# A change to a kernel

A Trainium2 kernel in raw Bass. Each change is traced through the code before it is run; then its result is given, and at the end why.

## The inputs

From the reference program:

~~~python
kernel_name = 'mk_prb_d4_jaxref_r8_78a222'
~~~

The reference program's inputs, by name, type and shape:

~~~text
L0_attn_x: float32 [2, 1024, 128]
L0_attn_Wq: float32 [128, 128]
L0_attn_bq: float32 [128]
L0_attn_Wdown: float32 [128, 32]
L0_attn_bdown: float32 [32]
L0_attn_Wup: float32 [32, 256]
L0_attn_bup: float32 [256]
L0_attn_Wout: float32 [128, 128]
L0_attn_bout: float32 [128]
L0_ffn_Ws: float32 [128, 8]
L0_ffn_bs: float32 [8]
L0_ffn_Wg: float32 [8, 128, 344]
L0_ffn_Wu: float32 [8, 128, 344]
L0_ffn_Wd: float32 [8, 344, 128]
L1_attn_W_in: float32 [128, 512]
L1_attn_conv_k: float32 [4, 128, 256]
L1_attn_conv_b: float32 [256]
L1_attn_W_x: float32 [256, 96]
L1_attn_W_dt: float32 [64, 256]
L1_attn_b_dt: float32 [256]
L1_attn_A_log: float32 [256, 16]
L1_attn_D: float32 [256]
L1_attn_W_out: float32 [256, 128]
L1_ffn_Wg: float32 [128, 16]
L1_ffn_w1: float32 [16, 128, 512]
L1_ffn_w2: float32 [16, 512, 128]
L2_attn_W_qkv: float32 [128, 384]
L2_attn_b_qkv: float32 [384]
L2_attn_W_proj: float32 [128, 128]
L2_attn_b_proj: float32 [128]
L2_ffn_gate_w: float32 [32, 128]
L2_ffn_w1: float32 [32, 128, 96]
L2_ffn_w3: float32 [32, 128, 96]
L2_ffn_w2: float32 [32, 96, 128]
L2_ffn_e_bias: float32 [32]
L3_attn_w_q: float32 [128, 1024]
L3_attn_w_k: float32 [128, 1024]
L3_attn_w_v: float32 [128, 1024]
L3_attn_w_o: float32 [1024, 128]
L3_ffn_hasher_w: float32 [32, 128]
L3_ffn_keys: float32 [32, 32]
L3_ffn_values_down: float32 [32, 128, 32]
L3_ffn_values_up: float32 [32, 32, 128]
L3_ffn_scale: float32 [1]
~~~

## The kernel

This version passes the check below. Parts that the changes do not touch are left out, as marked.

~~~python
from contextlib import ExitStack
import numpy as np
import concourse.bass as bass
from concourse import mybir
F32 = mybir.dt.float32
BF16 = mybir.dt.bfloat16
U32 = mybir.dt.uint32
ALU = mybir.AluOpType
ACT = mybir.ActivationFunctionType
AX = mybir.AxisListType
P = 128
D = 128
# ... lines 13 to 16 left out
CH = 512
# ... lines 18 to 22 left out
    def __init__(self, sem, base=0):
        self.sem, self.base, self.n = sem, base, 0
# ... lines 25 to 39 left out
    s.sb = lambda name, shape, dt=F32: s.ctx.enter_context(nc.sbuf_tensor(name + tag, shape, dt))
    def sem(name):
        handle = s.ctx.enter_context(nc.semaphore(name + tag))
        if g is not None:
            g.used.append(handle)
        return handle
    s.sem = sem
# ... lines 47 to 58 left out
def setup(nc, g, A):
    s = open_scope(nc, g)
    with s.ctx:
# ... lines 62 to 65 left out
        def _(sp):
            sp.dma_start(g.x[:], A["x"].rearrange("(i p) d -> p i d", p=P)).then_inc(loaded, 16)
            sp.dma_start(g.ident[:], A["ident"]).then_inc(loaded, 16)
# ... lines 69 to 89 left out
        def _(dve):
            dve.wait_ge(loaded, 32)
            nc.vector.tensor_copy(g.identb[:], g.ident[:]).then_inc(copied, 1)
            dve.wait_ge(copied, 1)
def residual_norm(nc, g, first, last):
    s = open_scope(nc, g)
    ps = g.ps
    with s.ctx:
# ... lines 98 to 111 left out
        def _(pe):
            if not first:
                for q in range(4):
                    for k in range(4):
                        i = 4 * q + k
                        mm = nc.tensor.transpose(ps[:, q, k * P:(k + 1) * P], g.branchT[:, i * P:(i + 1) * P], g.ident[:])
                    mm.then_inc(turned, 1)
            if not last:
                for q in range(4):
                    pe.wait_ge(normed, q + 1)
                    for k in range(4):
                        i = 4 * q + k
                        mm = nc.tensor.transpose(ps[:, 4 + q, k * P:(k + 1) * P], xn[:, i, :], g.ident[:])
# ... lines 125 to 158 left out
        def _(act):
# ... lines 160 to 163 left out
            for q in range(1, 4, 2):
                act.wait_ge(xturned, q + 1)
                nc.scalar.copy(g.xnT[:, q * CH:(q + 1) * CH], ps[:, 4 + q, :]).then_inc(xcopied, 1)
# ... lines 167 to 177 left out
def mixing_weights(s, W):
# ... lines 179 to 183 left out
    def load(sp):
        for n, t in m.tiles.items():
            sp.dma_start(t[:], W[n]).then_inc(m.loaded, 16)
    m.load = load
    return m
def head_mixing(nc, g, s, weights, first, late):
    QB, KB, OB = 6, 7, 5
    ps = g.ps
# ... lines 192 to 264 left out
    def turn(pe, t):
# ... lines 266 to 268 left out
        nc.tensor.transpose(ps[:, OB, 0:P], norm[:, t % 2, :], g.ident[:]).then_inc(turned, 1)
# ... lines 270 to 280 left out
    def copy_turned(act, t):
        act.wait_ge(turned, t + 1)
        nc.scalar.copy(oT[:, t % 2, :], ps[:, OB, 0:P]).then_inc(tcopied, 1)
# ... lines 284 to 381 left out
def stage_heads(sp, nc, qk, Q, K, n, landed):
    b, h0 = n // 4, (n % 4) * 4
    for dst, which, terms in ((Q, 0, SPLIT_Q), (K, 1, SPLIT_K)):
        src = qk[which].rearrange("s (h j) n -> s j h n", j=HD)
        for t, part in enumerate(terms):
            sp.dma_start(dst[HD * t:HD * (t + 1), :, :],
                         src[part][:, bass.ds(h0, 4), bass.ds(b * T, T)]).then_inc(landed, 16)
def project_and_route(nc, g, qk, Vp, Q, K, landed, r, experts, top, qscale, table):
    s = open_scope(nc, g)
    ps = g.ps
    E, KC = experts, top
# ... lines 393 to 395 left out
    with s.ctx:
# ... lines 397 to 423 left out
        before = s.sb("before", [P, E])
        owner = s.sb("owner", [P, 1])
# ... lines 426 to 474 left out
        def _(pe):
# ... lines 476 to 499 left out
            nc.tensor.matmul(ps[0:1, OWNER, 0:P], owner[:], g.ident[:], start=True, stop=True).then_inc(oturned, 1)
        @block.scalar
        def _(act):
            def chunk(c):
                for j in range(2):
# ... lines 505 to 507 left out
                    nc.scalar.copy(parts[:, c % 2, j, 0, :], whole[:, j, :]).then_inc(hi_done, 1)
                for j in range(2):
                    act.wait_ge(rest_done, c * 2 + (j + 1))
                    nc.scalar.copy(parts[:, c % 2, j, 1, :], rest[:, j, :]).then_inc(mid_done, 1)
# ... lines 512 to 516 left out
            nc.scalar.copy(r.owner[:], ps[0:1, OWNER, 0:P]).then_inc(ocopied, 1)
            act.wait_ge(ocopied, 1)
        @block.vector
        def _(dve):
# ... lines 521 to 596 left out
            then(nc.vector.tensor_reduce(owner[:], before[:], AX.X, ALU.add))
            nc.vector.tensor_scalar(owner[:], owner[:], float(E - 1), None, ALU.min).then_inc(owned, 1)
# ... lines 599 to 612 left out
def column_softmax_attention(nc, g, qk, Vp, Q, K, landed, outT, part, transfer, ahead):
    s = open_scope(nc, g)
    ps = g.ps
    AV = 6
    UN = KT * QUAD
    RING = 3
    GROUPS = 3
    PR = GROUPS * QUAD
    with s.ctx:
# ... lines 622 to 677 left out
        def _(pe):
            def scores(n, u):
# ... lines 680 to 684 left out
                bank = 2 * (u % RING)
                for half in range(2):
# ... lines 687 to 690 left out
                    mm = nc.tensor.matmul(ps[:, bank + half, a % CH:CH], K[e][:, h, jt * P:(jt + 1) * P], Q[e][:, h, a:b],
                                          start=True, stop=not diag)
                    if diag:
                        a = jt % 4 * P
                        mm = nc.tensor.matmul(ps[:, bank + half, a:a + P], g.identb[:], maskb[:], start=False, stop=True)
# ... lines 696 to 721 left out
        def _(act):
            def exp(n, u):
# ... lines 724 to 728 left out
                bank = 2 * (u % RING)
                src = ps[:, bank:bank + 2, :].rearrange("p b n -> p (b n)")[:, jt * P:T]
                nc.scalar.activation(probs[:, u % PR, jt * P:T], src, ACT.Exp, bias=negmax[:, u % PR:u % PR + 1],
                                     accum_out=total[:, u % PR:u % PR + 1]).then_inc(ex, 1)
            def step(n, more):
# ... lines 734 to 739 left out
                nc.scalar.copy(outT[:, h, b * T:(b + 1) * T], ps[:, AV:AV + 2, :].rearrange("p b n -> p (b n)")).then_inc(oc, 1)
# ... lines 741 to 747 left out
        def _(dve):
# ... lines 749 to 753 left out
            def largest(n, u):
# ... lines 755 to 758 left out
                bank = 2 * (u % RING)
                src = ps[:, bank:bank + 2, :].rearrange("p b n -> p (b n)")[:, jt * P:T]
# ... lines 761 to 776 left out
def route(nc, g, combT, experts, top, prefetch, meanwhile=None):
    s = open_scope(nc, g)
    ps = g.ps
    E = experts
    with s.ctx:
# ... lines 782 to 830 left out
        def _(act):
            for c in range(NCH):
                act.wait_ge(hashed, c + 1)
                nc.scalar.copy(hT[:, c * CH:(c + 1) * CH], ps[0:32, 1 + c, :]).then_inc(hcopied, 1)
# ... lines 835 to 839 left out
            for c in range(NCH):
                act.wait_ge(turned, c + 1)
                nc.scalar.copy(combT[0:3 * E, c * CH:(c + 1) * CH], ps[0:3 * E, 4 + c, :]).then_inc(copied, 1)
# ... lines 843 to 887 left out
def gated_experts(nc, g, W, experts, hidden, top, kind, gated=True, add=False, add_xn=False, beside=None, meanwhile=None):
    units = experts * hidden
    FT = -(-units // P)
    s = open_scope(nc, g)
    ps = g.ps
    GB, UB, CB, OB = 0, 2, 4, 5
    with s.ctx:
        combT = s.sb("combT", [P, NT], BF16)
        wg = s.sb("wg", [P, FT, P])
        wu = s.sb("wu", [P, FT, P]) if gated else None
        wd = s.sb("wd", [P, FT, P])
        sel = s.sb("sel", [P, FT, P], BF16)
        PIECE = 4
        pieces = -(-FT // PIECE)
        loaded = [s.sem(f"ge_loaded{k}") for k in range(pieces)]
        todo = [("wg", wg), ("wd", wd), ("sel", sel)] + ([("wu", wu)] if gated else [])
        def load_weights(sp):
            for k in range(pieces):
                a, b = k * PIECE, min((k + 1) * PIECE, FT)
                for n, t in todo:
                    sp.dma_start(t[:, a:b, :], W[n][:, a:b, :]).then_inc(loaded[k], 16)
        route(nc, g, combT, experts, top, load_weights, meanwhile)
        act_g = s.sb("act_g", [P, 2, CH])
        gu = s.sb("gu", [P, 2, CH])
        hid = s.sb("hid", [P, 2, CH])
        up = s.sem("ge_up")
        silud = s.sem("ge_silu")
        gud = s.sem("ge_gu")
        hidd = s.sem("ge_hidden")
        down = s.sem("ge_down")
        stored = s.sem("ge_out_copied")
        summed = s.sem("ge_out_summed")
        side = beside(nc, g, s, W) if beside else None
# ... lines 921 to 935 left out
        def _(pe):
            if side:
                pe.wait_ge(side.loaded, side.all_loaded)
            with pe.Fori(0, NCH) as c:
                where = bass.ds(c * CH, CH)
                n = c * FT
                def down_proj(f):
# ... lines 943 to 945 left out
                    nc.tensor.matmul(ps[:, OB, :], wd[:, f, :], hid[:, f % 2, :], start=(f == 0), stop=(f == FT - 1)).then_inc(down, 1)
                for f in range(FT):
# ... lines 948 to 953 left out
                    nc.tensor.matmul(ps[:, GB + f % 2, :], wg[:, f, :], g.xnT[:, where], start=True, stop=True).then_inc(up, 1)
                    if gated:
                        nc.tensor.matmul(ps[:, UB + f % 2, :], wu[:, f, :], g.xnT[:, where], start=True, stop=True)
                    pe.wait_ge(hidd, n + f)
                    nc.tensor.matmul(ps[:, CB, :], sel[:, f, :], combT[:, where], start=True, stop=True).then_inc(up, 1)
# ... lines 959 to 962 left out
                down_proj(FT - 1)
        @block.scalar
        def _(act):
            if side:
                act.wait_ge(side.loaded, side.all_loaded)
            with act.Fori(0, NCH) as c:
                n = c * FT
                for f in range(FT):
                    if side:
                        along(act, side.scalar, c, f, False)
                    act.wait_ge(up, n * 2 + (2 * f + 1))
                    act.wait_ge(gud if gated else hidd, n + (f - 1) if f >= 2 else n)
                    nc.scalar.activation(act_g[:, f % 2, :], ps[:, GB + f % 2, :], ACT.Silu).then_inc(silud, 1)
# ... lines 976 to 978 left out
        def _(dve):
            if side:
                dve.wait_ge(side.loaded, side.all_loaded)
            with dve.Fori(0, NCH) as c:
                n = c * FT
                where = bass.ds(c * CH, CH)
                for f in range(FT):
                    if side:
                        along(dve, side.vector, c, f, False)
                    dve.wait_ge(up, n * 2 + (2 * f + 2))
                    dve.wait_ge(silud, n + (f + 1))
                    if f >= 2:
                        dve.wait_ge(down, n + (f - 1))
                    if gated:
                        nc.vector.tensor_tensor(gu[:, f % 2, :], act_g[:, f % 2, :], ps[:, UB + f % 2, :], ALU.mult).then_inc(gud, 1)
                        dve.wait_ge(gud, n + (f + 1))
                    nc.vector.tensor_tensor(hid[:, f % 2, :], (gu if gated else act_g)[:, f % 2, :], ps[:, CB, :],
# ... lines 996 to 998 left out
                dve.wait_ge(down, n + FT)
# ... lines 1000 to 1015 left out
ES, CAP, FH = 16, P, 512
FS = FH // P
DUMP = ES * CAP
def scan_inputs(nc, g, W, t, r, dispatch, b_rows):
    s = open_scope(nc, g)
    ps = g.ps
    XS, RES, CV, DTB, BCB = 0, 2, 4, 6, 7
    TE = TILES * ES
    with s.ctx:
# ... lines 1025 to 1139 left out
        def _(act):
# ... lines 1141 to 1143 left out
            for c in range(NCH):
                here = slice(c * CH, (c + 1) * CH)
                act.wait_ge(resd, c + 1)
                nc.scalar.activation(t.sres[:, :, here], ps[:, RES:RES + G, :], ACT.Silu).then_inc(resc, 1)
                act.wait_ge(cvd, c + 1)
                nc.scalar.activation(t.uT[:, 0, here], ps[:, CV, :], ACT.Silu, bias=convb[:, 0:1])
                nc.scalar.activation(t.uT[:, 1, here], ps[:, CV + 1, :], ACT.Silu, bias=convb[:, 1:2]).then_inc(cvc, 1)
# ... lines 1151 to 1153 left out
                nc.scalar.copy(dtraw[:, 0, :], ps[0:DTR, DTB, :]).then_inc(dtc, 1)
# ... lines 1155 to 1157 left out
                nc.scalar.copy(brow[:, c % 2, :], ps[0:NS, BCB, :]).then_inc(bcopied, 1)
        @block.gpsimd
        def _(pool):
# ... lines 1161 to 1164 left out
            for i in range(TILES):
                nc.gpsimd.indirect_dma_start(dispatch, bass.IndirectOffsetOnAxis(ap=r.scatter[:, i:i + 1], axis=0),
# ... lines 1167 to 1240 left out
def state_scan(nc, g, W, t, r, b_rows, expert_out):
    s = open_scope(nc, g)
    ps = g.ps
    CB, DB, Y = 0, 2, 4
    RING = 4
    wide = lambda bank: ps[:, bank:bank + 2, :].rearrange("p b n -> p (b n)")
    with s.ctx:
# ... lines 1248 to 1280 left out
        def _(pe):
# ... lines 1282 to 1284 left out
            def spread_state(b, m):
                n = m + b * NS
                pe.wait_ge(readd, n * G + G)
                for half in range(2):
                    mm = nc.tensor.matmul(ps[:, CB + half, :], t.seln[:, bass.ds(m + NS, 1), :].rearrange("k a p -> k (a p)"),
                                          t.bc[:, b * T + half * CH:b * T + (half + 1) * CH], start=True, stop=True)
                mm.then_inc(spread, 1)
            def sum_state(m, e, k):
                pe.wait_ge(readd, m * G + (G + k + 1))
                for half in range(2):
                    mm = nc.tensor.matmul(ps[:, Y + 2 * k + half, :], g.ident[:], read[:, e, k, half * CH:(half + 1) * CH],
# ... lines 1296 to 1322 left out
        def _(act):
# ... lines 1324 to 1329 left out
            for c in range(NCH):
                act.wait_ge(outd, c + 1)
                nc.scalar.copy(g.branchT[:, c * CH:(c + 1) * CH], ps[:, CB + c % 2, :]).then_inc(outc, 1)
            act.wait_ge(outc, NCH)
        @block.gpsimd
        def _(pool):
            for b in range(B):
# ... lines 1337 to 1343 left out
                for i in range(b * TILES // B, (b + 1) * TILES // B):
                    nc.gpsimd.indirect_dma_start(back[:, i, :], None, expert_out,
                                                 bass.IndirectOffsetOnAxis(ap=r.gather[:, i:i + 1], axis=0)).then_inc(got, 16)
# ... lines 1347 to 1380 left out
def scan_and_experts(nc, g, W, dispatch, expert_out, b_rows):
    s = open_scope(nc, g)
    t, r = Tensors(), Tensors()
    with s.ctx:
# ... lines 1385 to 1398 left out
        scan_inputs(nc, g, W, t, r, dispatch, b_rows)
        switch_experts(nc, g, W, t, dispatch, expert_out)
        state_scan(nc, g, W, t, r, b_rows, expert_out)
def switch_experts(nc, g, W, t, dispatch, expert_out):
    s = open_scope(nc, g)
    ps = g.ps
    HB, OB, TB = 0, 2, 4
# ... lines 1406 to 1409 left out
    with s.ctx:
        rows = t.rows
        rowsT = s.sb("rowsT", [P, ES * CAP])
# ... lines 1413 to 1428 left out
        def _(sp):
            for e in range(SLOTS):
                sp.dma_start(w1[:, e, :], W["w1"][e]).then_inc(wl[e], 16)
                sp.dma_start(w2[:, e], W["w2"][e]).then_inc(wl[e], 16)
            def store(n, e):
                sp.wait_ge(oc, n + 1)
                sp.dma_start(expert_out[bass.ds(n * CAP, CAP), :], eo[:, e % 2, :]).then_inc(os_[e % 2], 16)
            with sp.Fori(0, ES // SLOTS - 1) as i:
                for e in range(SLOTS):
                    sp.wait_ge(od, i * SLOTS + (e + 1))
                    nxt = bass.ds(i * SLOTS + (e + SLOTS), 1)
                    sp.dma_start(w1[:, e, :], W["w1"][nxt].rearrange("a p f -> p (a f)")).then_inc(wl[e], 16)
                    sp.dma_start(w2[:, e], W["w2"][nxt].rearrange("a p f m -> p (a f) m")).then_inc(wl[e], 16)
# ... lines 1442 to 1449 left out
        def _(pe):
            pe.wait_ge(rowsl, 16)
            for q in range(4):
                for k in range(4):
                    mm = nc.tensor.transpose(ps[:, TB + q, k * P:(k + 1) * P], rows[:, 4 * q + k, :], g.ident[:])
                mm.then_inc(turned, 1)
            pe.wait_ge(tcopied, 4)
            with pe.Fori(0, ES // SLOTS) as i:
                for pair in range(0, SLOTS, 2):
                    for e in range(2):
# ... lines 1460 to 1462 left out
                        for f in range(FS):
                            mm = nc.tensor.matmul(ps[:, HB + e, f * CAP:(f + 1) * CAP], w1[:, slot, f * P:(f + 1) * P],
                                                  rowsT[:, bass.ds((i * SLOTS + slot) * CAP, CAP)], start=True, stop=True)
# ... lines 1466 to 1494 left out
        def _(dve):
            for q in range(4):
                dve.wait_ge(turned, q + 1)
                nc.vector.tensor_copy(rowsT[:, q * CH:(q + 1) * CH], ps[:, TB + q, :]).then_inc(tcopied, 1)
# ... lines 1499 to 1529 left out
def dilated_attention(nc, g, W, outT):
    s = open_scope(nc, g)
    ps = g.ps
    PB, TB, OB = 2, 4, 6
    WIDE = 3 * P
    UN = 2 * KT
    with s.ctx:
        w = s.sb("w3", [P, 3, P])
        mask = s.sb("mask3", [P, KT, WIDE])
# ... lines 1539 to 1543 left out
        masked = [s.sb(f"masked{h}", [P, WIDE]) for h in range(2)]
        probs = [[s.sb(f"probs3_{k}{h}", [P, WIDE]) for h in range(2)] for k in range(2)]
# ... lines 1546 to 1551 left out
        wloaded = s.sem("da_weights")
# ... lines 1553 to 1581 left out
        def _(sp):
# ... lines 1583 to 1590 left out
            sp.dma_start(w[:], W["wqkv"][0]).then_inc(wloaded, 16)
            sp.dma_start(mask[:], W["mask"]).then_inc(const, 16)
            regroup(0, 0)
            for hp in range(PAIRS):
                if hp < PAIRS - 1:
                    sp.wait_ge(projected, hp * 2 * NPROJ + 2 * NPROJ)
                    sp.dma_start(w[:], W["wqkv"][hp + 1]).then_inc(wloaded, 16)
# ... lines 1598 to 1600 left out
            sp.wait_ge(wloaded, 16 * PAIRS)
# ... lines 1602 to 1605 left out
        def _(pe):
            def project(n, b, j, bank):
                which, c = PROJ[j]
                if j == 0:
                    pe.wait_ge(wloaded, (n // B) * 16 + 16)
                if which in "qk":
                    a = b * T + c * CH
                    mm = nc.tensor.matmul(ps[:, bank, :], w[:, "qk".index(which), :], xr[:, a:a + CH], start=True, stop=True)
                else:
                    for k in range(4):
                        rows = xr[:, b * T + (4 * c + k) * P:b * T + (4 * c + k + 1) * P]
                        mm = nc.tensor.matmul(ps[:, bank, k * P:(k + 1) * P], rows, w[:, 2, :], start=True, stop=True)
# ... lines 1618 to 1636 left out
            def turn(n, b, qt, h):
# ... lines 1638 to 1641 left out
                for k in range(width(qt) // P):
                    bank, at = (TB, 0) if k == 0 else (TB + 1, k - 1)
                    mm = nc.tensor.transpose(ps[:, bank, at * P:(at + 1) * P], probs[qt % 2][h][:, k * P:(k + 1) * P], g.ident[:])
# ... lines 1645 to 1694 left out
        def _(act):
            def copy_projected(n, b, j, bank):
# ... lines 1697 to 1699 left out
                if which == "q":
                    nc.scalar.activation(Q[b][:, c * CH:(c + 1) * CH], ps[:, bank, :], ACT.Copy,
                                         scale=-HEAD3 ** -0.5).then_inc(copied, 1)
                elif which == "v":
                    nc.scalar.copy(V[b][:, 4 * c:4 * c + 4, :], ps[:, bank, :].rearrange("p (k d) -> p k d", d=P)).then_inc(copied, 1)
# ... lines 1705 to 1711 left out
            def copy_turned(n, b, qt, h):
# ... lines 1713 to 1716 left out
                nc.scalar.copy(farT[h][:, c0:c1, :, qt, :], src).then_inc(ev_act, 1)
            def copy_out(n, b, half):
                act.wait_ge(av, n * KT + 4 * (half + 1))
                dst = outT[:, bass.ds(n // B, 1), b * T + half * CH:b * T + (half + 1) * CH].rearrange("p a n -> p (a n)")
                nc.scalar.copy(dst, ps[:, OB + half, :]).then_inc(oc, 1)
# ... lines 1722 to 1757 left out
        def _(dve):
            def copy_projected(n, b, j, bank):
# ... lines 1760 to 1762 left out
                nc.vector.tensor_copy(K[b][:, c * CH:(c + 1) * CH], ps[:, bank, :]).then_inc(copied, 1)
# ... lines 1764 to 1822 left out
def route_to_slots(nc, g, layer, r, experts, top, blocks, dispatch, prefetch):
    s = open_scope(nc, g)
    ps = g.ps
    E, K = experts, top
    FILL = 1024
    MOST = NT // P
    with s.ctx:
# ... lines 1830 to 1853 left out
        before = s.sb("before", [P, E])
        owner = s.sb("owner", [P, 1])
# ... lines 1856 to 1866 left out
        def _(sp):
            sp.wait_ge(zeroed, 1)
            table = dispatch[0:blocks * P, :].rearrange("(p i) d -> p (i d)", p=P)
            for a in range(0, blocks * D, FILL):
                sp.dma_start(table[:, a:a + FILL], zero_rows[:]).then_inc(r.cleared, 16)
            prefetch(sp)
            sp.wait_ge(r.cleared, 16 * (blocks * D // FILL))
# ... lines 1874 to 1877 left out
        def _(pe):
# ... lines 1879 to 1887 left out
            nc.tensor.matmul(ps[0:1, 3, 0:P], owner[:], g.ident[:], start=True, stop=True).then_inc(turned, 1)
        @block.scalar
        def _(act):
# ... lines 1891 to 1893 left out
            nc.scalar.copy(r.owner[:], ps[0:1, 3, 0:P]).then_inc(activ, 1)
            act.wait_ge(activ, 2)
        @block.vector
        def _(dve):
# ... lines 1898 to 1940 left out
            then(nc.vector.tensor_reduce(owner[:], before[:], AX.X, ALU.add))
            nc.vector.tensor_scalar(owner[:], owner[:], float(E - 1), None, ALU.min).then_inc(owned, 1)
# ... lines 1943 to 1951 left out
def block_experts(nc, g, r, w, wd, hidden, experts, blocks, dispatch, results):
    s = open_scope(nc, g)
    ps = g.ps
    XT, GU, AT, YB = 0, 1, 3, 4
    QUADS, SLOTS = blocks // 4, 4
    with s.ctx:
        xb = s.sb("xb", [P, SLOTS, 4, D])
        xT = s.sb("xT", [P, 4 * P])
        act_g = s.sb("act_g", [P, 4, hidden])
        a = s.sb("a", [P, 4, hidden])
        aT = s.sb("aT", [hidden, 4 * P])
# ... lines 1963 to 1966 left out
        up = s.sem("be_up")
        silud = s.sem("be_silu")
        ad = s.sem("be_hidden")
        aturned = s.sem("be_hidden_turned")
        acopied = s.sem("be_hidden_turned_copied")
        down = s.sem("be_down")
        ycopied = s.sem("be_out_copied")
        ystored = [s.sem(f"be_out_stored{e}") for e in range(2)]
        scaled = s.sb("scaled", [P, r.same.shape[1], TILES, experts])
# ... lines 1976 to 1978 left out
        gu = ps[:, GU:GU + 2, 0:4 * hidden].rearrange("p b (k w) -> p b k w", w=2 * hidden)
# ... lines 1980 to 1994 left out
        def _(pe):
            def turn_rows(n):
# ... lines 1997 to 1999 left out
                for k in range(4):
                    mm = nc.tensor.transpose(ps[:, XT, k * P:(k + 1) * P], xb[:, n % SLOTS, k], g.ident[:])
                mm.then_inc(turned, 1)
            owners = {}
            def load_owners(n):
                owners[n] = nc.values_load_multi_w_load_instructions(r.owner[0:1, 4 * n:4 * n + 4], engines=[mybir.EngineType.PE],
                                                                     min_val=0, max_val=experts - 1)[1]
            def up_proj(n):
                pe.wait_ge(tcopied, n + 1)
                if n:
                    pe.wait_ge(ad, n)
                for k in range(4):
                    e = owners[n][k]
                    mm = nc.tensor.matmul(ps[:, GU + k // 2, k % 2 * 2 * hidden:(k % 2 + 1) * 2 * hidden], xT[:, k * P:(k + 1) * P],
                                          w[:, :, bass.ds(e * hidden, hidden)], start=True, stop=True)
                mm.then_inc(up, 1)
            def turn_hidden(n):
                pe.wait_ge(ad, n + 1)
                if n:
                    pe.wait_ge(acopied, n)
                for k in range(4):
                    mm = nc.tensor.transpose(ps[0:hidden, AT, k * P:(k + 1) * P], a[:, k], g.ident[:])
                mm.then_inc(aturned, 1)
            def down_proj(n):
                pe.wait_ge(acopied, n + 1)
                if n:
                    pe.wait_ge(ycopied, n)
                for k in range(4):
                    e = owners[n][k]
                    mm = nc.tensor.matmul(ps[:, YB, k * P:(k + 1) * P], aT[:, k * P:(k + 1) * P],
                                          wd[:, bass.ds(e, 1), :].rearrange("h a d -> h (a d)"), start=True, stop=True)
                mm.then_inc(down, 1)
            load_owners(0)
            turn_rows(0)
            for n in range(QUADS):
                up_proj(n)
                if n + 1 < QUADS:
                    load_owners(n + 1)
# ... lines 2038 to 2041 left out
                turn_hidden(n)
            down_proj(QUADS - 1)
        @block.scalar
        def _(act):
            def copy_out(n):
                act.wait_ge(down, n + 1)
                if n >= 2:
                    act.wait_ge(ystored[n % 2], 16 * (n // 2))
                nc.scalar.copy(yo[:, n % 2].rearrange("p k d -> p (k d)"), ps[:, YB, :]).then_inc(ycopied, 1)
            for n in range(QUADS):
                act.wait_ge(up, n + 1)
                if n:
                    act.wait_ge(ad, n)
                nc.scalar.activation(four(act_g), gu[:, :, :, 0:hidden], ACT.Silu).then_inc(silud, 1)
                if n:
                    copy_out(n - 1)
            copy_out(QUADS - 1)
        @block.vector
        def _(dve):
            def copy_rows(n):
                dve.wait_ge(turned, n + 1)
                if n:
                    dve.wait_ge(up, n)
                nc.vector.tensor_copy(xT[:], ps[:, XT, :]).then_inc(tcopied, 1)
            def weigh_choices():
                done = Count(ve)
                done.inc(nc.vector.tensor_tensor(scaled[:], r.same, r.val[:, None, :, :].to_broadcast([P, r.same.shape[1], TILES, experts]), ALU.mult))
                done.wait(dve)
                done.inc(nc.vector.tensor_reduce(r.weight[:], scaled[:], AX.X, ALU.add))
                done.wait(dve)
                done.inc(nc.vector.tensor_reduce(total[:], r.weight[:].rearrange("p k i -> p i k"), AX.X, ALU.add))
                done.wait(dve)
                done.inc(nc.vector.reciprocal(total[:], total[:]))
                done.wait(dve)
                done.inc(nc.vector.tensor_tensor(r.weight[:], r.weight[:], total[:, None, :].to_broadcast([P, r.same.shape[1], TILES]), ALU.mult))
                done.wait(dve)
            weigh_choices()
            copy_rows(0)
            for n in range(QUADS):
                dve.wait_ge(silud, n + 1)
                if n:
                    dve.wait_ge(aturned, n)
                nc.vector.tensor_tensor(four(a), four(act_g), gu[:, :, :, hidden:2 * hidden], ALU.mult).then_inc(ad, 1)
                if n + 1 < QUADS:
                    copy_rows(n + 1)
                dve.wait_ge(aturned, n + 1)
                if n:
                    dve.wait_ge(down, n)
                nc.vector.tensor_copy(aT[:], ps[0:hidden, AT, :]).then_inc(acopied, 1)
# ... lines 2091 to 2097 stand in the diff
    QUADS, SLOTS = blocks // 4, 4
    TOP = 2
    MOVES = TOP * TILES
    GROUP = 8
    FILL = 1024
    PLACES, FIRST, LAST = 5, 4, 13
    with s.ctx:
# ... lines 2105 to 2131 stand in the diff
        def _(sp):
            sp.wait_ge(mix.loaded, mix.all_loaded)
            sp.wait_ge(wloaded[0], 16 * wloaded[1])
            for half in range(2):
                sp.wait_ge(sent[half], 16 * MOVES // 2)
            for q in range(SLOTS):
                sp.dma_start(xb[:, q], rows(dispatch, q)).then_inc(xl[q], 16)
            for n, t in g.scan.items():
                sp.dma_start(t[:], ahead[n]).then_inc(g.scan_loaded, 16)
            sp.wait_ge(zeroed, 1)
            for a in range(0, clear.shape[1], FILL):
                sp.dma_start(clear[:, a:a + FILL], zero_rows[:]).then_inc(cleared, 16)
            for q in range(QUADS):
                if q + SLOTS < QUADS:
                    sp.wait_ge(turned, q + 1)
                    sp.dma_start(xb[:, q % SLOTS], rows(dispatch, q + SLOTS)).then_inc(xl[q % SLOTS], 16)
                sp.wait_ge(ycopied, q + 1)
                sp.dma_start(rows(results, q), yo[:, q % 2]).then_inc(ystored[q % 2], 16)
            for e in range(2):
                sp.wait_ge(ystored[e], 16 * QUADS // 2)
# ... lines 2152 to 2158 stand in the diff
                if n % GROUP == 0 and turn:
                    pool.wait_ge(sent[half], 16 * GROUP * turn)
                nc.gpsimd.indirect_dma_start(dispatch, bass.IndirectOffsetOnAxis(ap=r.slot[:, k, tile:tile + 1], axis=0),
                                             g.xn[:, tile, :], None).then_inc(sent[half], 16)
            for t in range(FIRST, LAST):
                mix.rotate(pool, t + 1)
                mix.weigh(pool, t)
            for e in range(2):
                pool.wait_ge(ystored[e], 16 * QUADS // 2)
            for n in range(MOVES):
                k, i = n // TILES, n % TILES
                turn, half = n // GROUP // 2, n // GROUP % 2
                if n % GROUP == 0 and turn:
                    pool.wait_ge(got[half], 16 * GROUP * turn)
                nc.gpsimd.indirect_dma_start(back[:, n, :], None, results,
                                             bass.IndirectOffsetOnAxis(ap=r.slot[:, k, i:i + 1], axis=0)).then_inc(got[half], 16)
        @block.tensor
        def _(pe):
            owners = {}
            def load_owners(q):
                owners[q] = nc.values_load_multi_w_load_instructions(r.owner[0:1, 4 * q:4 * q + 4], engines=[mybir.EngineType.PE],
                                                                     min_val=0, max_val=experts - 1)[1]
            def turn_rows(q):
                pe.wait_ge(xl[q % SLOTS], 16 * (q // SLOTS + 1))
                if q:
                    pe.wait_ge(tcopied, q)
                for k in range(4):
                    mm = nc.tensor.transpose(ps[:, XT, k * P:(k + 1) * P], xb[:, q % SLOTS, k], g.ident[:])
                mm.then_inc(turned, 1)
# ... lines 2188 to 2225 stand in the diff
                if k == 1 and q + 1 < QUADS:
                    load_owners(q + 1)
                    turn_rows(q + 1)
            pe.wait_ge(mix.loaded, mix.all_loaded)
            for t in range(2):
                mix.latent(pe, t)
                mix.project(pe, t)
            for t in range(TILES + 3):
                if 3 <= t:
                    mix.turn(pe, t - 3)
                for n in blocks_at(t, 0):
                    work(n)
                if 3 <= t:
                    mix.out(pe, t - 3)
                for n in blocks_at(t, 1):
                    work(n)
                if t + 2 < TILES:
                    mix.latent(pe, t + 2)
                for n in blocks_at(t, 2):
                    work(n)
                if t + 2 < TILES:
                    mix.project(pe, t + 2)
                for place in range(3, PLACES):
                    for n in blocks_at(t, place):
                        work(n)
        @block.scalar
        def _(act):
            def silu(n):
# ... lines 2254 to 2268 stand in the diff
                    act.wait_ge(down, n + 1)
                    if q >= 2:
                        act.wait_ge(ystored[q % 2], 16 * (q // 2))
                    nc.scalar.copy(yo[:, q % 2].rearrange("p k d -> p (k d)"), ps[:, YB, :]).then_inc(ycopied, 1)
            act.wait_ge(mix.loaded, mix.all_loaded)
            for t in range(2):
                mix.copy_latent(act, t)
            for t in range(TILES + 3):
                if 3 <= t:
                    mix.copy_turned(act, t - 3)
                for n in blocks_at(t, 0):
                    work(n)
                if 3 <= t:
                    mix.copy_out(act, t - 3)
                for n in blocks_at(t, 1):
                    work(n)
                if t + 2 < TILES:
                    mix.copy_latent(act, t + 2)
                for place in range(2, 4):
                    for n in blocks_at(t, place):
                        work(n)
                if t < TILES:
                    mix.exp(act, t)
                for n in blocks_at(t, 4):
                    work(n)
        @block.vector
        def _(dve):
# ... lines 2296 to 2306 stand in the diff
                    dve.wait_ge(up, 2 * 4 * (q - 1))
                nc.vector.tensor_copy(xT[:, q % 2, :], ps[:, XT, :]).then_inc(tcopied, 1)
            def work(n):
                q, k = n // 4, n % 4
                if n == 0:
                    copy_rows(0)
                    multiply(0)
                if n + 1 < blocks:
                    multiply(n + 1)
                if k == 1 and q + 1 < QUADS:
                    copy_rows(q + 1)
            nc.vector.memset(zero_rows[:], 0.0).then_inc(zeroed, 1)
            dve.wait_ge(mix.loaded, mix.all_loaded)
            mix.by_dimension(dve)
            mix.add_bias(dve, 0)
            for t in range(TILES + 2):
                if t + 1 < TILES:
                    mix.add_bias(dve, t + 1)
                for n in blocks_at(t, 0):
                    work(n)
                if 2 <= t:
                    mix.normalise(dve, t - 2)
                if t < TILES:
                    mix.scores(dve, t)
                for n in blocks_at(t, 1):
                    work(n)
                if t < TILES:
                    mix.sum_scores(dve, t)
                for n in blocks_at(t, 2):
                    work(n)
                if t < TILES:
                    mix.subtract_top(dve, t)
                for n in blocks_at(t, 3):
                    work(n)
                if 1 <= t <= TILES:
# ... lines 2342 to 2378 left out
def output_projection(nc, g, s, W, outT, terms, by_residue=False):
    OPB, OPN = 1, 3
    ps = g.ps
    wo = s.sb("op_weights", [P, terms, P])
    bo = s.sb("op_bias", [P, 1]) if "bout" in W else None
# ... lines 2384 to 2387 left out
    def sync(sp):
        sp.dma_start(wo[:], W["wout"]).then_inc(loaded, 16)
        if bo:
            sp.dma_start(bo[:], W["bout"]).then_inc(loaded, 16)
# ... lines 2392 to 2400 left out
    def scalar(act):
        act.wait_ge(loaded, ALL)
        for c in range(NCH):
# ... lines 2404 to 2410 left out
            else:
                nc.scalar.copy(dst, src).then_inc(stored, 1)
# ... lines 2413 to 2416 left out
def program(nc, A, out, scratch, layers=(0, 1, 2, 3)):
    g = open_scope(nc)
    with g.ctx:
# ... lines 2420 to 2423 left out
        g.ident = g.sb("ident", [P, P])
        g.identb = g.sb("identb", [P, P], BF16)
        g.ps = g.ctx.enter_context(nc.psum_tensor("ps", [P, 8, CH], F32))
# ... lines 2427 to 2450 left out
        g.bv = g.sb("bv", [P, P])
        g.maskb = g.sb("maskb", [P, P], BF16)
        g.const = g.sem("constants_loaded")
        setup(nc, g, A)
        scratch = dict(scratch, b_rows=b_rows, dispatch0=dispatch0, results0=results0, dispatch2=dispatch2, results2=results2)
        early = open_scope(nc, g)
        with early.ctx:
            W = weights(A, 1)
            g.scan = {n: early.sb(n, list(W[n].shape), BF16 if n == "seln" else F32) for n in SCAN_WEIGHTS}
            g.scan_loaded = early.sem("scan_weights_loaded")
            for n, layer in enumerate(layers[:2]):
                residual_norm(nc, g, first=(n == 0), last=False)
                LAYERS[layer](nc, g, A, scratch)
        clear_semaphores(nc, g.used)
        for layer in layers[2:]:
            residual_norm(nc, g, first=False, last=False)
            LAYERS[layer](nc, g, A, scratch)
        residual_norm(nc, g, first=False, last=True)
        finish(nc, g, out)
CONSTANTS = 16 * (17 + 32 // ES)
SCAN_WEIGHTS = ("win", "convk", "convb", "wxdt", "wxbc", "wdt", "bdt", "alog", "seln", "D")
BLOCKS0 = 40
BLOCKS2 = 96
def weights(A, layer):
    return {k[3:]: v for k, v in A.items() if k.startswith(f"L{layer}_")}
def layer0(nc, g, A, scratch):
    W = weights(A, 0)
    EXPERTS, TOP, HIDDEN = 8, 2, 344
    FT = -(-HIDDEN // P)
    dispatch, results = scratch["dispatch0"], scratch["results0"]
    s = open_scope(nc, g)
    r = Tensors()
    with s.ctx:
        r.slot = s.sb("slot", [P, TOP, TILES], U32)
        r.weight = s.sb("weight", [P, TOP, TILES])
# ... lines 2486 to 2492 stand in the diff
        for e in range(EXPERTS):
            for j in range(FT):
                row, end, at = e * HIDDEN + j * P, min(e * HIDDEN + (j + 1) * P, (e + 1) * HIDDEN), 0
                while row < end:
                    m = min(end - row, P - row % P)
                    pieces.append((e, j, at, row, m))
                    row, at = row + m, at + m
        mixing = mixing_weights(s, W)
# ... lines 2501 to 2507 stand in the diff
        mix_and_experts(nc, g, r, mixing, w, wd, (wloaded, 2 + len(pieces)), HIDDEN, EXPERTS, BLOCKS0, dispatch, results,
                        g.rows0_sent, g.rows0_back, back,
                        scratch["dispatch2"].rearrange("(p i) d -> p (i d)", p=P), weights(A, 1))
def layer1(nc, g, A, scratch):
    scan_and_experts(nc, g, weights(A, 1), scratch["dispatch"], scratch["expert_out"], scratch["b_rows"])
def layer2(nc, g, A, scratch):
    W = weights(A, 2)
    EXPERTS, TOP, HIDDEN = 32, 4, 96
    dispatch, results = scratch["dispatch2"], scratch["results2"]
    s = open_scope(nc, g)
    r = Tensors()
    with s.ctx:
        r.slot = s.sb("slot", [P, TOP, TILES], U32)
        r.weight = s.sb("weight", [P, TOP, TILES])
        r.owner = s.sb("owner_row", [1, P], U32)
        r.cleared = s.sem("rows_cleared")
        sent, got = g.rows2_sent, g.rows2_back
        GROUP = 8
        MOVES = TOP * TILES
        def send(pool, a, b):
            for n in range(a, b):
                i, k = n // TOP, n % TOP
                turn, half = n // GROUP // 2, n // GROUP % 2
                if n % GROUP == 0 and turn:
                    pool.wait_ge(sent[half], 16 * GROUP * turn)
                nc.gpsimd.indirect_dma_start(dispatch, bass.IndirectOffsetOnAxis(ap=r.slot[:, k, i:i + 1], axis=0),
                                             g.xn[:, i, :], None).then_inc(sent[half], 16)
        def send_at(pool, step):
            if step is None:
                for half in range(2):
                    pool.wait_ge(sent[half], 16 * MOVES // 2)
            else:
                send(pool, 2 * step, 2 * step + 2)
        ss = open_scope(nc, g)
        with ss.ctx:
# ... lines 2543 to 2546 left out
            projection = output_projection(nc, g, ss, W, outT, HEADS // QUAD)
            landed = [ss.sem(f"heads_landed{i}") for i in range(2)]
            sw = open_scope(nc, g)
            with sw.ctx:
                w = sw.sb("w_up", [P, 2, EXPERTS * HIDDEN])
                wd = sw.sb("w_down", [HIDDEN, EXPERTS, D])
                wloaded = sw.sem("w_loaded")
                r.same = g.branchT[:].rearrange("p (k i e) -> p k i e", i=TILES, e=EXPERTS)
                r.val = sw.sb("val", [P, TILES, EXPERTS])
                def load_expert_weights(sp):
                    sp.dma_start(w[:, 0], W["wg"].rearrange("p f n -> p (f n)")).then_inc(wloaded, 16)
                    sp.dma_start(w[:, 1], W["wu"].rearrange("p f n -> p (f n)")).then_inc(wloaded, 16)
                    for q in range(4):
                        row, end = q * HIDDEN, (q + 1) * HIDDEN
                        while row < end:
                            f, p0 = row // P, row % P
                            m = min(end - row, P - p0)
                            at = row - q * HIDDEN
                            sp.dma_start(wd[at:at + m, q:EXPERTS:4, :], W["wd"][p0:p0 + m, f:24:3, :]).then_inc(wloaded, 16)
                            row += m
                    sp.wait_ge(wloaded, 16 * 8)
                project_and_route(nc, g, scratch["qk"], Vp, Q, K, landed, r, EXPERTS, TOP, float(HD) ** -0.5, W["mask"])
                column_softmax_attention(nc, g, scratch["qk"], Vp, Q, K, landed, outT, 0, send_at, load_expert_weights)
                block_experts(nc, g, r, w, wd, HIDDEN, EXPERTS, BLOCKS2, dispatch, results)
            back = ss.sb("back", [P, MOVES, D])
            def fetch(pool, step):
                for n in range(2 * step, 2 * step + 2) if step is not None else []:
# ... lines 2574 to 2577 left out
                    nc.gpsimd.indirect_dma_start(back[:, n, :], None, results,
                                                 bass.IndirectOffsetOnAxis(ap=r.slot[:, k, i:i + 1], axis=0)).then_inc(got[half], 16)
            column_softmax_attention(nc, g, scratch["qk"], Vp, Q, K, landed, outT, 1, fetch, projection.sync)
            project_and_combine(nc, g, r, back, projection, got, TOP)
def layer3(nc, g, A, scratch):
    W = weights(A, 3)
    s = open_scope(nc, g)
    with s.ctx:
        outT = s.sb("outT3", [P, PAIRS, NT])
        dilated_attention(nc, g, W, outT)
        projection = output_projection(nc, g, s, W, outT, PAIRS, by_residue=True)
        gated_experts(nc, g, W, experts=32, hidden=32, top=4, kind="keys", gated=False, add=True, add_xn=True,
                      meanwhile=projection)
LAYERS = {0: layer0, 1: layer1, 2: layer2, 3: layer3}
def _layouts(i):
    f, bf = np.float32, np.dtype("bfloat16")
    A = {"x": i["L0_attn_x"].reshape(NT, D), "ident": np.eye(P, dtype=f)}
# ... lines 2595 to 2658 left out
    def experts(layer, up, gate, down, n, hidden):
        ft = -(-n * hidden // P)
        pad = ft * P - n * hidden
        def cols(w):
            w = np.pad(w.transpose(1, 0, 2).reshape(D, n * hidden), ((0, 0), (0, pad)))
            return w.reshape(D, ft, P)
        A[f"L{layer}_wg"] = cols(gate)
        if up is not None:
            A[f"L{layer}_wu"] = cols(up)
        w = np.pad(down.reshape(n * hidden, D), ((0, pad), (0, 0)))
        A[f"L{layer}_wd"] = w.reshape(ft, P, D).transpose(1, 0, 2)
        owner = np.arange(ft * P) // hidden
        one = (owner[None, :] == np.arange(n)[:, None]).astype(bf)
        A[f"L{layer}_sel"] = np.concatenate([one] * 3 + [np.zeros((P - 3 * n, ft * P), bf)]).reshape(P, ft, P)
        A[f"L{layer}_iota"] = np.broadcast_to(np.arange(n, dtype=f), (P, n))
    experts(0, i["L0_ffn_Wu"], i["L0_ffn_Wg"], i["L0_ffn_Wd"], 8, 344)
    A["L0_wr"] = i["L0_ffn_Ws"]
    A["L0_br"] = np.broadcast_to(i["L0_ffn_bs"], (P, 8))
    experts(2, i["L2_ffn_w3"], i["L2_ffn_w1"], i["L2_ffn_w2"], 32, 96)
    A["L2_wr"] = i["L2_ffn_gate_w"].T
    A["L2_br"] = np.broadcast_to(i["L2_ffn_e_bias"], (P, 32))
    experts(3, None, i["L3_ffn_values_down"], i["L3_ffn_values_up"], 32, 32)
# ... lines 2681 to 2699 left out
~~~

## The check

Each version is built for the chip and then run in the instruction-level simulator with its race detector on. The run must end, and the outputs must be finite and agree with the reference within bounds. A version can fail by a data race, a semaphore race, a deadlock, NaN or inf, wrong values, a read of memory that it has not written, or a refusal by the build. The simulator fills memory that was never written with NaN and refuses most reads of bytes that still belong to an earlier tile.

## Change 1, to the kernel above

~~~diff
--- before.py
+++ after.py
@@ -2091,7 +2091,7 @@
 def mix_and_experts(nc, g, r, mixing, w, wd, wloaded, hidden, experts, blocks, dispatch, results, sent, got, back, clear, ahead):
     s = open_scope(nc, g)
     ps = g.ps
-    GB, UB, XT, AT, YB = 0, 1, 2, 3, 4
+    GU, XT, YB = 0, 3, 4
     FT = -(-hidden // P)
     WIDE = FT * P
     size = lambda j: min(P, hidden - j * P)
@@ -2105,27 +2105,25 @@
         mix = head_mixing(nc, g, s, mixing, FIRST, LAST)
         xb = s.sb("xb", [P, SLOTS, 4, D])
         xT = s.sb("xT", [P, 2, 4 * P])
-        act_g = s.sb("act_g", [P, 2, hidden])
+        act_g = s.sb("act_g", [P, 2, WIDE])
         a = s.sb("a", [P, 2, WIDE])
-        aT = s.sb("aT", [P, 2, WIDE])
         yo = s.sb("yo", [P, 2, 4, D])
         zero_rows = s.sb("zero_rows", [P, FILL])
         zeroed, cleared = s.sem("me_zeroed"), s.sem("me_next_table_cleared")
         xl = [s.sem(f"me_rows_loaded{e}") for e in range(SLOTS)]
-        acleared = s.sem("me_hidden_cleared")
+        wcleared = s.sem("me_weights_end_cleared")
         turned = s.sem("me_rows_turned")
         tcopied = s.sem("me_rows_turned_copied")
         up = s.sem("me_up")
         silud = s.sem("me_silu")
         ad = s.sem("me_hidden")
-        aturned = s.sem("me_hidden_turned")
-        acopied = s.sem("me_hidden_turned_copied")
         down = s.sem("me_down")
         ycopied = s.sem("me_out_copied")
         ystored = [s.sem(f"me_out_stored{e}") for e in range(2)]
         added = s.sem("me_added")
         block = s.ctx.enter_context(nc.Block())
         rows = lambda table, n: table[n * 4 * P:(n + 1) * 4 * P, :].rearrange("(k p) d -> p k d", p=P)
+        gates = ps[:, GU:GU + 3, :].rearrange("p b n -> p (b n)").rearrange("p (e k j n) -> p e k j n", e=2, k=2, j=FT)
         until = lambda t: blocks * (min(max(t, FIRST), LAST) - FIRST) // (LAST - FIRST)
         blocks_at = lambda t, place: range(until(t), until(t + 1))[place:place + 1]
         @block.sync
@@ -2152,7 +2150,7 @@
             sp.wait_ge(cleared, 16 * clear.shape[1] // FILL)
         @block.gpsimd
         def _(pool):
-            nc.gpsimd.memset(a[:, :, hidden:WIDE], 0.0).then_inc(acleared, 1)
+            nc.gpsimd.memset(w[:, :, experts * hidden:experts * hidden + WIDE - hidden], 0.0).then_inc(wcleared, 1)
             for n in range(MOVES):
                 tile, k = n // TOP, n % TOP
                 turn, half = n // GROUP // 2, n // GROUP % 2
@@ -2188,38 +2186,32 @@
             def up_proj(n):
                 q, k = n // 4, n % 4
                 pe.wait_ge(tcopied, q + 1)
-                if n:
-                    pe.wait_ge(ad, n)
+                if n >= 2:
+                    pe.wait_ge(ad, n - 1)
                 e = owners[q][k]
-                rowsT = xT[:, q % 2, k * P:(k + 1) * P]
-                nc.tensor.matmul(ps[:, GB, 0:hidden], rowsT, w[:, 0, bass.ds(e * hidden, hidden)], start=True, stop=True).then_inc(up, 1)
-                nc.tensor.matmul(ps[:, UB, 0:hidden], rowsT, w[:, 1, bass.ds(e * hidden, hidden)], start=True, stop=True).then_inc(up, 1)
-            def turn_hidden(n):
-                pe.wait_ge(ad, n + 1)
-                if n:
-                    pe.wait_ge(acopied, n)
-                for j in range(FT):
-                    mm = nc.tensor.transpose(ps[:, AT, j * P:(j + 1) * P], a[:, n % 2, j * P:(j + 1) * P], g.ident[:])
-                mm.then_inc(aturned, 1)
+                for m in range(2):
+                    for j in range(FT):
+                        mm = nc.tensor.matmul(gates[:, n % 2, m, j], w[:, m, bass.ds(e * hidden + j * P, P)], xT[:, q % 2, k * P:(k + 1) * P],
+                                              start=True, stop=True)
+                    mm.then_inc(up, 1)
             def down_proj(n):
                 q, k = n // 4, n % 4
-                pe.wait_ge(acopied, n + 1)
+                pe.wait_ge(ad, n + 1)
                 if k == 0 and q:
                     pe.wait_ge(ycopied, q)
                 e = owners[q][k]
                 for j in range(FT):
-                    mm = nc.tensor.matmul(ps[:, YB, k * P:(k + 1) * P], aT[0:size(j), n % 2, j * P:(j + 1) * P],
+                    mm = nc.tensor.matmul(ps[:, YB, k * P:(k + 1) * P], a[0:size(j), n % 2, j * P:(j + 1) * P],
                                           wd[0:size(j), j, bass.ds(e, 1), :].rearrange("h a d -> h (a d)"),
                                           start=(j == 0), stop=(j == FT - 1))
                 mm.then_inc(down, 1)
             def work(n):
                 q, k = n // 4, n % 4
                 if n == 0:
-                    pe.wait_ge(acleared, 1)
+                    pe.wait_ge(wcleared, 1)
                     load_owners(0)
                     turn_rows(0)
                     up_proj(0)
-                turn_hidden(n)
                 if n + 1 < blocks:
                     up_proj(n + 1)
                 down_proj(n)
@@ -2254,15 +2246,11 @@
                 act.wait_ge(up, 2 * n + 1)
                 if n >= 2:
                     act.wait_ge(ad, n - 1)
-                nc.scalar.activation(act_g[:, n % 2, :], ps[:, GB, 0:hidden], ACT.Silu).then_inc(silud, 1)
+                nc.scalar.activation(act_g[:, n % 2, :], gates[:, n % 2, 0].rearrange("p j n -> p (j n)"), ACT.Silu).then_inc(silud, 1)
             def work(n):
                 q, k = n // 4, n % 4
                 if n == 0:
                     silu(0)
-                act.wait_ge(aturned, n + 1)
-                if n >= 2:
-                    act.wait_ge(down, n - 1)
-                nc.scalar.copy(aT[:, n % 2, :], ps[:, AT, 0:WIDE]).then_inc(acopied, 1)
                 if n + 1 < blocks:
                     silu(n + 1)
                 if k == 3:
@@ -2296,11 +2284,9 @@
             def multiply(n):
                 dve.wait_ge(up, 2 * n + 2)
                 dve.wait_ge(silud, n + 1)
-                if n == 0:
-                    dve.wait_ge(acleared, 1)
                 if n >= 2:
-                    dve.wait_ge(aturned, n - 1)
-                nc.vector.tensor_tensor(a[:, n % 2, 0:hidden], act_g[:, n % 2, :], ps[:, UB, 0:hidden], ALU.mult).then_inc(ad, 1)
+                    dve.wait_ge(down, n - 1)
+                nc.vector.tensor_tensor(a[:, n % 2, :], act_g[:, n % 2, :], gates[:, n % 2, 1].rearrange("p j n -> p (j n)"), ALU.mult).then_inc(ad, 1)
             def copy_rows(q):
                 dve.wait_ge(turned, q + 1)
                 if q >= 2:
@@ -2486,7 +2472,7 @@
         r.owner = s.sb("owner_row", [1, P], U32)
         r.cleared = s.sem("rows_cleared")
         back = s.sb("back", [P, TOP * TILES, D])
-        w = s.sb("w_up", [P, 2, EXPERTS * HIDDEN])
+        w = s.sb("w_up", [P, 2, EXPERTS * HIDDEN + FT * P - HIDDEN])
         wd = s.sb("w_down", [P, FT, EXPERTS, D])
         wloaded = s.sem("w_loaded")
         pieces = []
@@ -2501,7 +2487,7 @@
         def load_weights(sp):
             mixing.load(sp)
             for k, name in enumerate(("wg", "wu")):
-                sp.dma_start(w[:, k], W[name].rearrange("p f n -> p (f n)")[:, 0:EXPERTS * HIDDEN]).then_inc(wloaded, 16)
+                sp.dma_start(w[:, k, 0:EXPERTS * HIDDEN], W[name].rearrange("p f n -> p (f n)")[:, 0:EXPERTS * HIDDEN]).then_inc(wloaded, 16)
             for e, j, at, row, m in pieces:
                 sp.dma_start(wd[at:at + m, j, e, :], W["wd"][row % P:row % P + m, row // P, :]).then_inc(wloaded, 16)
         route_to_slots(nc, g, 0, r, EXPERTS, TOP, BLOCKS0, dispatch, load_weights)
~~~

### Trace

1. The diff, hunk by hunk.
 - Constants: `GU, XT, YB = 0, 3, 4` replaces GB 0, UB 1, XT 2, AT 3, YB 4.
 - Buffers: `act_g` grows to [P, 2, WIDE] and `aT` goes. Semaphores `acleared`, `aturned` and `acopied` go, and `wcleared` arrives. `gates` is a view over banks 0 to 2.
 - gpsimd: the memset moves from the tail of `a` to the tail of `w`.
 - PE: `up_proj` makes six matmuls of 128 columns with two increments, `turn_hidden` goes, and `down_proj` reads `a`.
 - ACT: silu reads `gates[:, n % 2, 0]`, and the aT copy goes.
 - DVE: multiply reads `gates[:, n % 2, 1]`, and its wait becomes `down`.
 - layer0: `w` is wider by FT * P - HIDDEN, and its DMA destination is cut to the old width.

2. Sizes. hidden = 344, FT = 3, WIDE = 384. Three banks hold 1536 fp32 columns, and 2·2·3·128 = 1536, so the view is exact. The offset of `gates[:, e, m, j]` is 768e + 384m + 128j. The places are:
 - e=0, m=0: columns 0-383, bank 0.
 - e=0, m=1: columns 384-511 in bank 0, then 512-767 in bank 1.
 - e=1, m=0: columns 768-1023 in bank 1, then 1024-1151 in bank 2.
 - e=1, m=1: columns 1152-1535, bank 2.
 Every matmul output starts at a multiple of 128 and stays inside one bank, so the one-bank limit holds. XT 3 and YB 4 are clear of it, and head mixing uses 5, 6 and 7.

3. Are the reads of `w` in bounds and written? The last one is e=7, j=2: 7·344 + 256 = 2664, ending at 2792. The new width is 2752 + 40 = 2792. The memset covers 2752:2792 for both halves and the DMA covers 0:2752. `pe.wait_ge(wcleared, 1)` precedes the first up_proj. The sync queue waits for `wloaded[0]` before it loads `xb`, and PE waits for `xl`, so the loaded weights are in as well. For e < 7 the tail columns are the next expert's weights, which are finite. This closes.

4. Is the arithmetic the same? The stationary operand is w [d, 128 hidden], the moving operand is xT [d, 128 rows], and the output is [hidden, rows]. The product `a` has that layout, so `a[0:size(j), n % 2, j*P:(j+1)*P]` is hidden by rows. It serves directly as the stationary operand against wd [hidden, d]. For j=2, size is 88, so rows 88-127 with the neighbour's units are never contracted. The transpose is rightly unnecessary.

5. Slot reuse in SBUF. multiply(2) overwrites a slot 0 after `down >= 1`, which is down_proj(0). multiply(39) waits for down >= 38, which is down_proj(37), the last user of slot 1. silu(2) overwrites act_g slot 0 after ad >= 1, which is multiply(0). copy_rows keeps its wait on up, still two increments a block, and the second follows the last matmul. These hold.

6. Deadlock. PE order is up(0), up(1), down(0), up(2), down(1). up(2) needs ad 1, down(0) needs ad 1, and down(1) needs ad 2. DVE does multiply(0) on up 2 and silud 1, then multiply(1) on up 4 and silud 2. multiply(2) needs down 1, issued before up(2). ACT's silu(1) needs up 3, and copy-out of q=0 needs down 4. Middle trip n=20: up(21) needs ad 20, from multiply(19), which needs down 18. At the end, down(39) needs ad 40. No cycle appears.

7. Bytes in `gates` over two slots: up_proj(n) waits ad >= n-1, so multiply(n-2) is done. That multiply itself waited for silu(n-2). The same columns are not overwritten early.

8. Does the byte view suffice for PSUM? The Trainium skill's PSUM page says two engines on one bank and quadrant collide even at disjoint columns, and that guards must go by bank. Take the first block. up_proj(0) does m=0 into bank 0 and increments `up` to 1. ACT's `act.wait_ge(up, 2 * n + 1)` with n=0 passes at 1, and silu(0) reads columns 0-383 of bank 0. PE goes on without any wait to m=1, j=0, writing columns 384-511 of bank 0. Can anything order these two? PE's next waits are tcopied for block 1, and ad, which only begins at n=2. Both come after the m=1 matmuls. ACT does not wait for up 2. Nothing orders the write and the read.

9. The next block. up(1) has no ad wait, since `if n >= 2` is false. It writes m=0, j=0 and 1 at columns 768-1023 of bank 1. multiply(0) reads 384-767, of which 512-767 are bank 1, after up 2 and silud 1. PE and DVE are unordered on bank 1. For a middle trip, up(20) waits only for ad 19 (multiply(18)) and writes bank 1 and bank 0, while multiply(19) needs bank 2 and silu(19) reads columns 768-1151 in banks 1 and 2. silu(19) is not awaited by up(20), so this repeats. The old code waited `ad >= n` for each n and kept GB and UB in separate banks, so both protections went together.

10. ACT against DVE: silu(1) waits up 3 and reads 768-1023 of bank 1, while multiply(0) reads bank 1 at 512-767. silu(1) waits for no ad, so this pair is unordered as well.

11. PSUM flags. Each gate matmul is start=True, stop=True, so clearing a neighbour's bits leaves finished data alone. YB has one group open at a time, issued in order on PE. No wrong sum arises there.

12. Operand legality: the gpsimd memset is to SBUF, and DVE takes one PSUM input and one from SBUF. ACT reads PSUM contiguously across two banks; the advanced page allows reading several banks with one instruction. Nothing is refused on these lines.

13. Weighing: arithmetic, bounds, SBUF reuse and progress hold. The layout puts two engines into bank 0 in the first block with no wait between them, and into bank 1 from the second. The likely first report is a PSUM bank conflict between the PE write of m=1 and ACT's silu read. The remaining doubt is whether the detector judges disjoint columns of one bank.

Verdict before the run: it fails with a data race (chance of passing: 27 in 100).

### Result

The version was refused by the build.

~~~text
AssertionError: a register-held lhsT / LDWEIGHTS address is not supported with float32 operands
  line 2173, in mix_and_experts: @block.tensor
  line 2229, in _: work(n)
  line 2214, in work: up_proj(0)
  line 2194, in up_proj: mm = nc.tensor.matmul(gates[:, n % 2, m, j], w[:, m, bass.ds(e * hidden + j * P, P)], xT[:, q % 2, k * P:(k + 1) * P],
~~~

## Trying a fix

The message refuses line 2194. There `w[:, m, bass.ds(e * hidden + j * P, P)]` is the second matmul argument, the stationary operand, and `w` is float32. Its start comes from `owners[q][k]`, a register value. Before the change `rowsT` was stationary at a fixed address and `w` was moving, so the swap in `up_proj` set the refusal off. `down_proj` keeps the register-held `wd` as moving operand and is legal.

The direct product needs stationary weights at a fixed address. A vector copy of one expert's 2 by 384 columns into a two-slot buffer supplies them and keeps the transposes out. Returning `w` to the moving side would bring them back.

Steps 8 to 10 also show two engines in one PSUM bank. `up_proj` must await the previous product, and silu both gate halves.

~~~diff
--- before.py
+++ after.py
@@ -2108,4 +2108,5 @@
         act_g = s.sb("act_g", [P, 2, WIDE])
         a = s.sb("a", [P, 2, WIDE])
+        wx = s.sb("wx", [P, 2, 2, WIDE])
         yo = s.sb("yo", [P, 2, 4, D])
         zero_rows = s.sb("zero_rows", [P, FILL])
@@ -2113,4 +2114,5 @@
         xl = [s.sem(f"me_rows_loaded{e}") for e in range(SLOTS)]
         wcleared = s.sem("me_weights_end_cleared")
+        staged = s.sem("me_weights_staged")
         turned = s.sem("me_rows_turned")
         tcopied = s.sem("me_rows_turned_copied")
@@ -2187,10 +2189,10 @@
                 q, k = n // 4, n % 4
                 pe.wait_ge(tcopied, q + 1)
-                if n >= 2:
-                    pe.wait_ge(ad, n - 1)
-                e = owners[q][k]
+                pe.wait_ge(staged, n + 1)
+                if n:
+                    pe.wait_ge(ad, n)
                 for m in range(2):
                     for j in range(FT):
-                        mm = nc.tensor.matmul(gates[:, n % 2, m, j], w[:, m, bass.ds(e * hidden + j * P, P)], xT[:, q % 2, k * P:(k + 1) * P],
+                        mm = nc.tensor.matmul(gates[:, n % 2, m, j], wx[:, n % 2, m, j * P:(j + 1) * P], xT[:, q % 2, k * P:(k + 1) * P],
                                               start=True, stop=True)
                     mm.then_inc(up, 1)
@@ -2209,5 +2211,4 @@
                 q, k = n // 4, n % 4
                 if n == 0:
-                    pe.wait_ge(wcleared, 1)
                     load_owners(0)
                     turn_rows(0)
@@ -2244,5 +2245,5 @@
         def _(act):
             def silu(n):
-                act.wait_ge(up, 2 * n + 1)
+                act.wait_ge(up, 2 * n + 2)
                 if n >= 2:
                     act.wait_ge(ad, n - 1)
@@ -2282,4 +2283,13 @@
         @block.vector
         def _(dve):
+            owners = {}
+            def stage(n):
+                q, k = n // 4, n % 4
+                if k == 0:
+                    owners[q] = nc.values_load_multi_w_load_instructions(r.owner[0:1, 4 * q:4 * q + 4], engines=[mybir.EngineType.DVE],
+                                                                         min_val=0, max_val=experts - 1)[1]
+                if n >= 2:
+                    dve.wait_ge(up, 2 * (n - 1))
+                nc.vector.tensor_copy(wx[:, n % 2], w[:, :, bass.ds(owners[q][k] * hidden, WIDE)]).then_inc(staged, 1)
             def multiply(n):
                 dve.wait_ge(up, 2 * n + 2)
@@ -2297,5 +2307,10 @@
                 if n == 0:
                     copy_rows(0)
+                    dve.wait_ge(wcleared, 1)
+                    stage(0)
+                    stage(1)
                     multiply(0)
+                if n + 2 < blocks:
+                    stage(n + 2)
                 if n + 1 < blocks:
                     multiply(n + 1)
~~~

All stationary operands here now have fixed addresses. `stage(n + 2)` waits for `up_proj(n)`, which `multiply(n)` already awaited, and stands before `multiply(n + 1)`, so no cycle appears. The last copy ends at 7 * 344 + 384 = 2792, inside `w`. `copy_rows(0)` orders it after the weight load. The bank overlaps are closed too. The risks are 6 KiB more per partition against the 3 KiB freed with `aT`, and owner registers on the vector engine. Chance of passing: 73 in 100.

The patched version passed the check.

The pass confirms that fixed-address stationary weights end the refusal; the patched version was not run on a chip. It cures that fault. The waits on `ad` and `up` are more order than the refusal asks for; they serve the banks of steps 8 to 10, and no run tested them alone. They give up the overlap between one block's gate matmuls and the previous block's reads, and each block gains a weight copy. ScalarE could copy instead.

## Why change 1 failed

The deciding rule comes from the build's message: a float32 stationary operand may not start at a register-held address. The code before change 1 met it because `rowsT` started at a Python-known place and the register-held `w` slice was the moving operand. The owner is known only at run time, so with `w` stationary the slice must first be copied to a fixed place.

On a chip. The build refuses this version, so no program exists and nothing reaches a chip.

The trace in hindsight. Step 12 went wrong: "Nothing is refused on these lines." It checked the gpsimd memset and the DVE and ACT operands, but no TensorE operand. Step 4 had already recorded that the stationary operand is `w`, yet it tested only the product and the layout. That a float32 stationary operand may start at a register value was assumed.

The printed code gave a hint. The float32 matmuls with `bass.ds(e ...)` in the old `up_proj`, in `down_proj` and in `block_experts` all put that slice third, as the moving operand. The dynamic stationary operand in `spread_state` is `t.seln`, and `seln` is BF16.

Step 13 and the verdict expected a PSUM bank conflict or data race as the first report; the build refused the kernel before any run. The bank sharing of steps 8 to 10 follows from the printed waits, but no run tested it. One clause of step 8 is inexact: PE first waits on `ad` in `down_proj(0)`, before `up_proj(2)`. That wait also comes after both gate halves of blocks 0 and 1, so the step's conclusion holds. The patched version keeps the shared banks and orders their users: `up_proj` waits for `ad` of the previous block, and silu for both increments of `up`.

To carry over. When a change swaps the two operands of a matmul, check the new stationary operand's dtype and whether its start is a register value: this build refuses a register-held float32 lhsT, while the same float32 slice was accepted as the moving operand.
